# A change to a kernel

A Trainium2 kernel in raw Bass. Each change is traced through the code before it is run; then its result is given, and at the end why.

## The inputs

From the reference program:

~~~python
kernel_name = 'mk_adj_ffn_d1_adj_r2_2343b5'
~~~

The reference program's inputs, by name, type and shape:

~~~text
x: float32 [2048, 512]
adj: float32 [2048, 2048]
L0_gnn_W: float32 [8, 512, 64]
L0_gnn_a1: float32 [8, 64]
L0_gnn_a2: float32 [8, 64]
L0_gnn_W1: float32 [256, 512]
L0_gnn_b1: float32 [256]
L0_gnn_W2: float32 [128, 256]
L0_gnn_b2: float32 [128]
L0_gnn_W3: float32 [256, 128]
L0_gnn_b3: float32 [256]
L0_gnn_W4: float32 [512, 256]
L0_gnn_b4: float32 [512]
L0_ffn_gate_W: float32 [512, 8]
L0_ffn_gate_b: float32 [8]
L0_ffn_expert_W: float32 [8, 512, 512]
L0_ffn_expert_b: float32 [8, 512]
~~~

## The kernel

This version passes the check below. Parts that the changes do not touch are left out, as marked.

~~~python
from contextlib import ExitStack
import concourse.bass as bass
from concourse import mybir
ALU = mybir.AluOpType
ACT = mybir.ActivationFunctionType
AX = mybir.AxisListType
F32 = mybir.dt.float32
F32R = mybir.dt.float32r
BF16 = mybir.dt.bfloat16
RMAX = bass.bass_isa.ReduceOp.max
P = 128
N = 2048
F = 512
H = 8
D = 64
DX = D + 1
NT = N // P
KF = F // P
CH = 512
NC = N // CH
TC = CH // P
E = 8
PARTS = 3
# ... lines 24 to 26 left out
ALPHA = 0.2
# ... lines 28 to 33 left out
STEEP = float(2 ** 64)
def layer_kernel(nc, x, adj_t, w, a1, a2, w1, b1, w2, b2, w3, b3, w4, b4,
                 gate_w, gate_b, expert_w, expert_b, ident, head_pick, before, route, prefix, out):
    with ExitStack() as whole:
        def sb(stack, name, shape, dt=F32, side=None):
            return stack.enter_context(nc.sbuf_tensor(name, shape, dt, side=side))
        def ps(stack, name, shape, dt=F32):
            return stack.enter_context(nc.psum_tensor(name, shape, dt))
        def sem(name):
            return whole.enter_context(nc.semaphore(name))
        id_sb = sb(whole, "id_sb", [P, P])
# ... lines 45 to 49 left out
        sums_kept = ExitStack()
        num = sb(sums_kept, "num", [P, NT, H, DX], side="right")
        colsum = sb(sums_kept, "colsum", [P, H, DX], side="right")
        attention = ExitStack()
        scale = sb(attention, "scale", [P, NT, H, 2])
        adj_bf = sb(attention, "adj_bf", [P, 2, NT, CH], BF16)
        steep_d = sb(attention, "steep_d", [P, NT, H])
# ... lines 57 to 62 stand in the diff
            xt_hi = sb(st, "xt_hi", [P, 2, KF, CH], F32R)
            xt_lo = sb(st, "xt_lo", [P, 2, KF, CH], F32R)
            xn = sb(st, "xn", [P, TC, F])
            adj_in2 = sb(st, "adj_in2", [P, 2, CH])
# ... lines 67 to 72 left out
            wa_hi = sb(st, "wa_hi", [P, KF, 2 * H], F32R)
            wa_lo = sb(st, "wa_lo", [P, KF, 2 * H], F32R)
            stats = sb(st, "stats", [P, NT, 6])
            mv = sb(st, "mv", [P, NT, 2])
# ... lines 77 to 99 stand in the diff
                    def load(k):
                        sp.dma_start(xs[:, k * TC:(k + 1) * TC, :], x_tiles[:, k * TC:(k + 1) * TC, :]).then_inc(x_in[k], 16)
                    load(0)
                    sp.dma_start(w_raw[:], w.rearrange("(k p) c -> p k c", p=P)).then_inc(w_in, 16)
                    sp.dma_start(id_sb[:], ident).then_inc(id_in, 16)
                    sp.dma_start(a_in[:, 0, :], a1.partition_broadcast(P)).then_inc(a_in_s, 16)
# ... lines 106 to 112 stand in the diff
                        sp.dma_start((adj_in, adj_in2)[j % 2][:], adj_tiles[:, j * 2:(j + 1) * 2, 0:CH]).then_inc(a0_in[j % 2], 16)
                @block.gpsimd
                def _(pool):
                    pool.memset(half[:], -0.5).then_inc(half_done, 1)
                    pool.memset(eps[:], LN_EPS).then_inc(half_done, 1)
                    pool.memset(num[:, :, :, D:DX], 1.0).then_inc(ones_done, 1)
                    pool.memset(colsum[:, :, D:DX], float(N)).then_inc(ones_done, 1)
                    pool.wait_ge(half_done, 2)
                    def deviation(k):
                        mine = rstd[:, k * TC:(k + 1) * TC]
                        pool.wait_ge(mean_done, TC * (k + 1))
                        pool.tensor_tensor(mine, mv[:, k * TC:(k + 1) * TC, 1], eps[:], ALU.add).then_inc(var_done, 1)
                        pool.wait_ge(var_done, k + 1)
                        pool.tensor_tensor(mine, mine, half[:], ALU.pow).then_inc(rstd_done, 1)
# ... lines 127 to 129 left out
                    for i in range(2):
                        pool.tensor_tensor(wa_prod[:, i], w_raw[:], a_in[:, i:i + 1, :].broadcast_to([P, KF, F]), ALU.mult).then_inc(wa_step, 1)
                        if i == 0:
                            deviation(1)
                    for k in range(2, NC):
                        deviation(k)
# ... lines 136 to 141 stand in the diff
                        dve.wait_ge(x_in[k], 16)
                        tiles = range(k * TC, (k + 1) * TC)
                        for t in tiles:
# ... lines 145 to 148 left out
                    def normalise(k):
# ... lines 150 to 152 left out
                        for u in range(TC):
                            t = k * TC + u
                            dve.tensor_scalar(xn[:, u, :], xs[:, t, :], mv[:, t, 0:1], rstd[:, t:t + 1], ALU.subtract, ALU.mult).then_inc(xn_done, 1)
# ... lines 156 to 188 left out
                    dve.wait_ge(wa_sum, 2)
                    dve.tensor_copy(wa_hi[:], wa[:]).then_inc(wa_cut, 1)
                    dve.wait_ge(wa_cut, 1)
                    dve.tensor_tensor(wa_lo[:], wa[:], wa_hi[:].bitcast(F32), ALU.subtract).then_inc(wa_cut, 1)
                    statistics(2)
                    for k in range(1, NC):
                        cut_lo(k)
                        if k + 1 < NC:
                            normalise(k + 1)
                        if k + 2 < NC:
                            statistics(k + 2)
# ... lines 200 to 205 stand in the diff
                    act.activation(w_hi[:], w_raw[:], ACT.Copy).then_inc(whi_done, 1)
                    def cut_hi(k):
                        for f in range(KF):
                            act.wait_ge(xt_done, k * KF + f + 1)
                            act.activation(xt_hi[:, k % 2, f, :], p_x[:, f, :], ACT.Copy).then_inc(xhi_done, 1)
                    def wh_copy(k, tiles):
                        for u in tiles:
                            t = k * TC + u
                            act.wait_ge(wh_done, t + 1)
                            act.activation(num[:, t, :, 0:D], p_wh[:, u % 2, :].rearrange("p (h d) -> p h d", h=H), ACT.Copy).then_inc(wh_out, 1)
                    def rows_copy(k):
                        here = slice(k * CH, (k + 1) * CH)
                        act.wait_ge(rows_done, k + 1)
                        act.activation(rows[:, here], p_rows[:], ACT.Copy).then_inc(rows_out, 1)
                        act.wait_ge(rows_out, k + 1)
                        act.activation(s_rows3[0:H, here], rows[0:H, here], ACT.Copy).then_inc(p1_s, 1)
# ... lines 222 to 227 stand in the diff
                        if k:
                            second_part(k - 1)
                            rows_copy(k)
# ... lines 231 to 243 stand in the diff
                    def turn(k):
                        for u in range(TC):
                            pe.wait_ge(xn_done, k * TC + u + 1)
                            for f in range(KF):
                                mm = pe.transpose(p_x[:, f, u * P:(u + 1) * P],
                                                  xn[:, u, f * P:(f + 1) * P], id_sb[:])
                                if u == TC - 1:
                                    mm.then_inc(xt_done, 1)
                    def wh(k, tiles):
                        for u in tiles:
                            if k * TC + u >= 2:
                                pe.wait_ge(wh_out, k * TC + u - 1)
                            for f in range(KF):
# ... lines 257 to 259 left out
                                mm = pe.matmul(p_wh[:, u % 2, :], lo, w_hi[:, f, :], start=False, stop=(f == KF - 1))
                            mm.then_inc(wh_done, 1)
                    def logits(k):
                        if k:
                            pe.wait_ge(rows_out, k)
                        for n, (l, r) in enumerate([(wa_hi, xt_hi), (wa_hi, xt_lo), (wa_lo, xt_hi)]):
                            for f in range(KF):
                                mm = pe.matmul(p_rows[:], l[:, f, :], r[:, k % 2, f, :], start=(n + f == 0), stop=(n == 2 and f == KF - 1))
                        mm.then_inc(rows_done, 1)
                    turn(0)
                    pe.wait_ge(wlo_done, 1)
                    for k in range(NC):
                        pe.wait_ge(xlo_done, (k + 1) * KF)
                        if k:
                            logits(k)
# ... lines 275 to 304 stand in the diff
                    for b in range(2):
                        ahead_of(tt * 2 + b + 1, 1 - b)
                        behind(tt * 2 + b, b)
# ... lines 308 to 310 left out
            with nc.Block() as block:
                @block.sync
                def _(sp):
                    for q in range(0, 96, 32):
                        sp.dma_start(s_rows3[q + H:q + H + 1, 0:N - CH], s_rows3[q:q + 1, CH:N]).then_inc(shift_s, 16)
# ... lines 316 to 324 stand in the diff
                    mm.then_inc(cs_done, 1)
# ... lines 326 to 384 stand in the diff
            m1 = sb(st, "m1", [P, NG, JG, CH], BF16)
            m0 = sb(st, "m0", [P, RB, JG, CH], BF16)
            sums = sb(st, "sums", [P, 2, TC, 2, DX])
            parts = sb(st, "parts", [P, TC // 2, 2, PARTS, DX])
            fill = sb(st, "fill", [P, P], BF16)
            empty = sb(st, "empty", [P, TC])
            p_acc = ps(st, "p_acc", [P, TC, CH])
            p_s = ps(st, "p_s", [P, 2, CH])
            adj_in_s, conv_done = sem("adj_in_s"), sem("conv_done")
            s_ready, relu_done, m1_ready, m1_used, m0_ready = (
                sem("s_ready"), sem("relu_done"), sem("m1_ready"), sem("m1_used"), sem("m0_ready"))
            tiles_done, acc_read, sums_used, scaled, fill_s = (
                sem("tiles_done"), sem("acc_read"), sem("sums_used"), sem("scaled"), sem("fill_s"))
# ... lines 398 to 403 stand in the diff
                        with eng.Fori(0, H // 2) as hh:
                            for hb in range(2):
                                body((cc * 2 + cb) * H + hh * 2 + hb, cc * 2 + cb, hh * 2 + hb, hb, cb)
            with nc.Block() as block:
                @block.sync
                def _(sp):
                    for c in range(1, NC):
                        with sp.Fori(0, NT // 2) as j:
                            sp.wait_ge(conv_done, (c - 1) * (NT // 2) + 1 + j)
                            sp.dma_start(adj_in[:], adj_tiles[:, bass.ds(j * 2, 2), c * CH:(c + 1) * CH]).then_inc(adj_in_s, 16)
                @block.gpsimd
                def _(pool):
# ... lines 416 to 444 stand in the diff
                        for h in range(H):
                            if c < NC - 1:
# ... lines 447 to 453 stand in the diff
                    def evacuate(n):
                        act.wait_ge(parts_used, n + 1)
                        for i in range(HALF):
                            act.wait_ge(tiles_done, n * HT + TC + i + 1)
                            act.activation(parts[:, i].rearrange("p m k d -> p (m k d)"), p_acc[:, i, 0:DXX], ACT.Copy).then_inc(acc_copied, 1)
                    def body(n, c, h, hb, cb):
# ... lines 460 to 472 left out
                def _(dve):
                    dve.sem_inc(m0_ready, NG)
                    dve.memset(fill[:], 0.0).then_inc(fill_s, 1)
                    def evacuate(n, hb):
                        dve.wait_ge(sums_used, n + 1)
                        for i in range(HALF, TC):
                            dve.wait_ge(tiles_done, n * HT + TC + i + 1)
                            dve.tensor_reduce(sums[:, 1 - hb, i], p_acc[:, i, 0:DXX].rearrange("p (m k d) -> p m d k", m=2, k=PARTS),
                                              AX.X, ALU.add).then_inc(acc_read, 1)
                    def body(n, c, h, hb, cb):
                        dve.wait_ge(conv_done, c * (NT // 2) + 1)
                        for g in range(NG):
# ... lines 485 to 488 left out
                            dve.wait_ge(m1_ready, n * NG + g + 1)
                            dve.tensor_tensor(m0[:, g % RB], edges, m1[:, g], ALU.subtract).then_inc(m0_ready, 1)
                            if g == 0:
# ... lines 492 to 497 stand in the diff
                    pe.sem_inc(tiles_done, TC)
                    pe.matmul(p_s[:, 0, :], pick[:, 0, :], s_rows3[:, 0:CH], start=True, stop=True).then_inc(s_ready, 1)
                    pe.wait_ge(fill_s, 1)
                    for i in range(TC):
                        pe.matmul(p_acc[:, i, :], fill[:], fill[:, 0:1].broadcast_to([P, CH]), start=True, stop=True).then_inc(tiles_done, 1)
                    def body(n, c, h, hb, cb):
                        for g in range(NG):
                            if g == 1:
                                pe.wait_ge(relu_done, n * NG * JG + 2 * NG * JG)
                                pe.matmul(p_s[:, 1 - hb, :], pick[:, bass.ds(h + 1, 1), :].rearrange("p a c -> p (a c)"),
                                          s_rows3[:, bass.ds(c * CH, CH)], start=True, stop=True).then_inc(s_ready, 1)
                            pe.wait_ge(m1_ready, n * NG + g + 1)
                            for i in range(TC):
# ... lines 511 to 515 left out
                                for j in range(JG):
                                    mm = pe.matmul(p_acc[:, i, 0:DXX // 2], m1[:, g, j, i * P:(i + 1) * P],
# ... lines 518 to 521 left out
                            for i in range(TC):
                                for j in range(JG):
                                    mm = pe.matmul(p_acc[:, i, DXX // 2:DXX], m0[:, g % RB, j, i * P:(i + 1) * P],
# ... lines 525 to 539 left out
        with ExitStack() as st:
# ... lines 541 to 546 left out
            h_sb = sb(st, "h_sb", [P, 2, TC, F])
# ... lines 548 to 558 left out
            half = sb(st, "half2", [P, TC])
# ... lines 560 to 565 left out
            half_s, rden_s, h_out, min_s = sem("half_s"), sem("rden_s"), sem("h_out"), sem("min_s")
            exp_s, enc_s, gr_out, g_turned = sem("exp_s"), sem("enc_s"), sem("gr_out"), sem("g_turned")
# ... lines 568 to 573 left out
            raw, at = {}, 0
# ... lines 575 to 580 left out
            def choose(dve, tiles, gt, eq):
                count = tiles.stop - tiles.start
                mine = scores[:, tiles]
# ... lines 584 to 600 left out
            def heads_out(eng, c):
                mine = num[:, c * TC:(c + 1) * TC]
# ... lines 603 to 607 left out
            with nc.Block() as block:
# ... lines 609 to 628 left out
                def _(pool):
# ... lines 630 to 640 left out
                    def deviation(c):
                        pool.wait_ge(mean_s, TC * (c + 1))
                        pool.tensor_tensor(rstd[:], mv[:, :, 1], eps[:], ALU.add).then_inc(var_s, 1)
                        pool.wait_ge(var_s, c + 1)
                        pool.tensor_tensor(rstd[:], rstd[:], half[:], ALU.pow).then_inc(rstd_s, 1)
                    steps([(-1, heads), (0, residual), (1, deviation)])
                @block.vector
                def _(dve):
                    def inverse(c):
                        if c:
                            dve.wait_ge(h_out, c)
                        dve.reciprocal(rden[:], num[:, c * TC:(c + 1) * TC, :, D]).then_inc(rden_s, 1)
                        if c == 0:
                            heads_out(dve, c)
                    def negative(c):
                        dve.wait_ge(h_out, c + 1)
# ... lines 657 to 662 stand in the diff
                                dve.wait_ge(raw_hi, i + 1)
                                dve.tensor_tensor(cut[name][1][:], raw[name], cut[name][0][:].bitcast(F32), ALU.subtract).then_inc(raw_lo, 1)
                    def elu(c):
                        dve.wait_ge(exp_s, 2 * c + 2)
                        dve.scalar_tensor_tensor(h_sb[:, c % 2], e_sb[:], -1.0, h_sb[:, c % 2], ALU.add, ALU.add).then_inc(enc_s, 1)
                    def enc_lo(c):
                        for f in range(KF):
                            dve.wait_ge(e_hi, c * KF + f + 1)
                            dve.tensor_tensor(et_lo[:, f, :], p_t[:, f, :], et_hi[:, f, :].bitcast(F32), ALU.subtract).then_inc(e_lo, 1)
                    def hidden_lo(c, first, slots):
                        for n, slot in enumerate(slots, first):
                            dve.wait_ge(y_act, c * 10 + 2 * n + 2)
                            dve.tensor_tensor(y_lo[:, slot, :], y_f[:, slot, :], y_hi[:, slot, :].bitcast(F32), ALU.subtract).then_inc(y_cut, 1)
# ... lines 676 to 713 left out
                def _(act):
                    def cut_weights(c):
                        if c == 0:
                            for i, (name, src, k, m_) in enumerate(layers):
                                act.wait_ge(raw_in[i], 16)
                                act.activation(cut[name][0][:], raw[name], ACT.Copy).then_inc(raw_hi, 1)
                            act.wait_ge(b_in, 64)
# ... lines 721 to 727 stand in the diff
                            act.activation(et_hi[:, f, :], p_t[:, f, :], ACT.Copy).then_inc(e_hi, 1)
                    hidden = [(0, b1_sb[:, 0:1], 0), (1, b1_sb[:, 1:2], 1), (2, b2_sb[:, 0:1], 0),
                              (0, b3_sb[:, 0:1], 0), (1, b3_sb[:, 1:2], 1)]
                    def relu(c, which):
                        for n in which:
                            bank, bias, slot = hidden[n]
                            act.wait_ge(mm_done, c * 9 + (5 if n == 3 else n + 1))
                            act.activation(y_f[:, slot, :], p_m[:, bank, :], ACT.Relu, bias=bias).then_inc(y_act, 1)
                            act.activation(y_hi[:, slot, :], p_m[:, bank, :], ACT.Relu, bias=bias).then_inc(y_act, 1)
                    def norm_hi(c):
                        for f in range(KF):
                            act.wait_ge(turned2, c * KF + f + 1)
                            act.activation(et_hi[:, f, :], p_t[:, f, :], ACT.Copy).then_inc(n_hi, 1)
                    def rows_out(c):
# ... lines 742 to 750 left out
                def _(pe):
                    def product(dst, name, o, k, hi, lo):
                        w_h, w_l = cut[name]
                        for n, (l, r) in enumerate([(w_h, hi), (w_l, hi), (w_h, lo)]):
                            for f in range(k):
                                mm = pe.matmul(dst, l[:, f, o * P:(o + 1) * P], r[:, f, :], start=(n + f == 0), stop=(n == 2 and f == k - 1))
                        return mm
                    def turn(src, done):
                        for f in range(KF):
                            for i in range(TC):
                                mm = pe.transpose(p_t[:, f, i * P:(i + 1) * P], src[:, i, f * P:(f + 1) * P], id_sb[:])
# ... lines 762 to 784 left out
                    def layer4(c):
# ... lines 786 to 789 left out
                        for i in range(TC):
                            for n, (l, r) in enumerate([(y_hi, w_h), (y_hi, w_l), (y_lo, w_h)]):
                                for f in range(2):
                                    mm = pe.matmul(p_m[:, i, :], l[:, f, i * P:(i + 1) * P], r[:, f, :],
# ... lines 794 to 800 left out
                    def gate(c):
                        pe.wait_ge(n_lo, (c + 1) * KF)
                        w_h, w_l = cut["gate"]
                        for n, (l, r) in enumerate([(w_h, et_hi), (w_l, et_hi), (w_h, et_lo)]):
                            for f in range(KF):
                                mm = pe.matmul(p_m[0:E, 3, :], l[:, f, :], r[:, f, :], start=(n + f == 0), stop=(n == 2 and f == KF - 1))
                        mm.then_inc(g_done, 1)
                    def turn_scores(c):
                        pe.wait_ge(gr_out, c + 1)
                        for i in range(TC):
                            mm = pe.transpose(p_m[:, 3, i * E:(i + 1) * E], g_rows[:, i * P:(i + 1) * P], id_sb[0:E, 0:E])
# ... lines 812 to 815 left out
        with ExitStack() as st:
# ... lines 817 to 823 left out
            iota_bf = sb(st, "iota_bf", [P, P], BF16)
            tile_t_bf = sb(st, "tile_t_bf", [P, NT], BF16)
            rest_bf = sb(st, "rest_bf", [P, 2 * NT], BF16)
# ... lines 827 to 851 left out
            one_r = eb_bc[:, E // 2:, :].rearrange("p e f -> p (e f)").bitcast(BF16).rearrange("p (t r) -> p t r", t=2 * NT)
# ... lines 853 to 858 left out
            eb_in, sc_step, ex2_s, ewhi_s, ewlo_s = sem("eb_in"), sem("sc_step"), sem("ex2_s"), sem("ewhi_s"), sem("ewlo_s")
            prefix_done, node_done, q_scaled, ids_done = sem("prefix_done"), sem("node_done"), sem("q_scaled"), sem("ids_done")
            xg_in = [sem(f"xg_in{r}") for r in range(XR)]
            turned3, xthi_s, xtlo_s, y_done, y_s = sem("turned3"), sem("xthi_s"), sem("xtlo_s"), sem("y_done"), sem("y_s")
            y_out = [sem(f"y_out{r}") for r in range(XR)]
            GB = E
# ... lines 865 to 871 stand in the diff
                    for r in range(XR):
                        body(k * XR + r, k, r, False)
                for r in range(XR):
                    body(NS - XR + r, NS // XR - 1, r, r == XR - 1)
            with nc.Block() as block:
                @block.sync
                def _(sp):
                    sp.wait_ge(xn2_out, 16 * NC)
                    sp.dma_start(route_sb[:], route).then_inc(route_in, 16)
                    sp.wait_ge(node_done, 1)
                    for e in range(E):
                        sp.dma_start(eb_bc[:, e, :], expert_b[e].partition_broadcast(P)).then_inc(eb_in, 16)
                    def body(s, k, r, last):
                        sp.wait_ge(y_s, s + 1 + XR)
# ... lines 886 to 931 left out
                def _(dve):
                    steps = [0]
                    def step(ins):
                        steps[0] += 1
                        ins.then_inc(sc_step, 1)
                        dve.wait_ge(sc_step, steps[0])
# ... lines 938 to 963 left out
                    step(dve.tensor_reduce(base[:, 0, :], cmp_e, AX.X, ALU.add))
                    step(dve.tensor_scalar(base[:, 1, :], base[:, 0, :], float(P), None, ALU.mult))
                    step(dve.tensor_tensor(pos_e[:], ahead[:, 0:NT, :], base[:, 1:2, :].broadcast_to([P, NT, E]), ALU.add))
                    step(dve.tensor_tensor(pos_e[:], pos_e[:], sel[:], ALU.mult))
                    step(dve.tensor_reduce(pos[:, 1, :], pos_e[:], AX.X, ALU.max))
                    step(dve.tensor_reduce(pos[:, 0, :], pos_e[:], AX.X, ALU.add))
                    step(dve.tensor_tensor(pos[:, 0, :], pos[:, 0, :], pos[:, 1, :], ALU.subtract))
                    by_node = pos[:].rearrange("p a t -> p (a t)")
                    step(dve.tensor_tensor(ge, by_node.unsqueeze(2).broadcast_to([P, 2 * NT, NS + 1]),
                                           bound.unsqueeze(1).broadcast_to([P, 2 * NT, NS + 1]), ALU.is_ge))
                    step(dve.tensor_reduce(tile_no[:], ge, AX.X, ALU.add))
                    step(dve.scalar_tensor_tensor(rest_bf[:], tile_no[:], -float(P), by_node, ALU.mult, ALU.add))
                    step(dve.tensor_tensor(own_q, ge[:, :, 0:NS], ge[:, :, 1:NS + 1], ALU.subtract))
                    assert steps[0] == AT_Q
# ... lines 978 to 985 stand in the diff
                    step(dve.tensor_reduce(begun, cmp_s, AX.X, ALU.add))
                    step(dve.tensor_scalar(slot_e[:], begun, -1.0, None, ALU.add))
                    cut_lo(DVE_CUTS[0])
                    dve.wait_ge(node_done, 1)
                    step(dve.tensor_copy(ahead[:].rearrange("p t e -> p (t e)")[:, 0:2 * NS], p_r[:, 256:256 + 2 * NS]))
                    by_slot = ahead[:].rearrange("p t e -> p (t e)")[:, 0:2 * NS].rearrange("p (a s) -> p a s", a=2)
                    dve.scalar_tensor_tensor(ids[:], by_slot[:, 1, :], float(P), by_slot[:, 0, :], ALU.mult, ALU.add).then_inc(ids_done, 1)
                    for e in DVE_CUTS[1:]:
                        cut_lo(e)
                    def lo(s, r):
                        dve.wait_ge(xthi_s, s + 1)
                        dve.tensor_tensor(xt_lo[:, r, :], p_t[:, r, :], xt_hi[:, r, :].bitcast(F32), ALU.subtract).then_inc(xtlo_s, 1)
# ... lines 998 to 1023 left out
                    for t in range(NT):
                        for a in range(2):
# ... lines 1026 to 1029 left out
                            dve.scalar_tensor_tensor(x2[:, t, :], back[:, i % GB, :], wts[:, a, t:t + 1], x2[:, t, :],
                                                     ALU.mult, ALU.add).then_inc(mixed, 1)
                @block.tensor
                def _(pe):
                    pe.wait_ge(small_in, 48)
                    pe.wait_ge(sc_step, AT_SEL)
                    counts = p_r[:, 0:(NT + 1) * E].rearrange("p (t e) -> p t e", e=E)
                    pe.matmul(counts, prefix_sb[:, 0, :], sel_bf[:], start=True, stop=False, skip_group_check=True)
                    for t in range(NT):
                        mm = pe.matmul(counts[:, t + 1:, :], prefix_sb[:, 1, :], sel_bf[:, t:t + 1, :].broadcast_to([P, NT - t, E]),
# ... lines 1040 to 1047 stand in the diff
                    def turn(k, r):
                        pe.wait_ge(xg_in[r], k * 16 + 16)
                        for f in range(KF):
                            mm = pe.transpose(p_t[:, r, f * P:(f + 1) * P], xg[:, r, f * P:(f + 1) * P], id_sb[:])
                        mm.then_inc(turned3, 1)
                    def body(s, k, r, last):
                        if not last:
                            turn(k + (r + 1) // XR, (r + 1) % XR)
                        e = pe.value_load(slot_e[0:1, bass.ds(s, 1)], min_val=0, max_val=E - 1)
                        pe.wait_ge(xtlo_s, s + 1)
                        pe.wait_ge(y_s, s + 1)
                        for f in range(KF):
# ... lines 1060 to 1063 left out
                            mm = pe.matmul(p_y[:, r, :], lo, w_h, start=False, stop=(f == KF - 1))
# ... lines 1065 to 1070 left out
def kernel(x, adj, L0_gnn_W, L0_gnn_a1, L0_gnn_a2, L0_gnn_W1, L0_gnn_b1, L0_gnn_W2, L0_gnn_b2, L0_gnn_W3, L0_gnn_b3,
# ... lines 1072 to 1076 left out
    head_pick = np.zeros((96, H + 1, P), np.float32)
# ... lines 1078 to 1080 left out
    by_p = lambda row: np.broadcast_to(row.astype(np.float32), (P, row.size))
    route = np.concatenate([by_p(np.arange(P) - P), by_p(P * np.arange(NS + 1)), by_p(np.arange(NT)),
                            np.arange(P, dtype=np.float32)[:, None]], axis=1)
    prefix = np.concatenate([np.triu(np.ones((P, P)), 1), np.ones((P, P))], axis=1).astype(ml_dtypes.bfloat16)
    arrays = {
        "x": np.asarray(x),
        "adj_t": np.asarray(adj).T,
        "w": np.asarray(L0_gnn_W).transpose(1, 0, 2).reshape(F, H * D),
        "a1": np.asarray(L0_gnn_a1).reshape(-1), "a2": np.asarray(L0_gnn_a2).reshape(-1),
        "w1": np.asarray(L0_gnn_W1).T, "b1": np.asarray(L0_gnn_b1).reshape(-1, P).T,
        "w2": np.asarray(L0_gnn_W2).T, "b2": np.asarray(L0_gnn_b2).reshape(-1, P).T,
        "w3": np.asarray(L0_gnn_W3).T, "b3": np.asarray(L0_gnn_b3).reshape(-1, P).T,
        "w4": np.asarray(L0_gnn_W4).T, "b4": np.asarray(L0_gnn_b4),
# ... lines 1094 to 1100 stand in the diff
    nc = bacc.Bacc("TRN2", target_bir_lowering=False, num_devices=1)
    feeds, aps = {}, []
    for name, a in arrays.items():
        a = np.ascontiguousarray(a)
# ... lines 1105 to 1110 left out
~~~

## The check

Each version is built for the chip and then run in the instruction-level simulator with its race detector on. The run must end, and the outputs must be finite and agree with the reference within bounds. A version can fail by a data race, a semaphore race, a deadlock, NaN or inf, wrong values, a read of memory that it has not written, or a refusal by the build. The simulator fills memory that was never written with NaN and refuses most reads of bytes that still belong to an earlier tile. The race detector takes semaphore waits and drains, with what follows from them, as order. Queue order serves between TensorE's matmuls and transposes, except in the row-tile case below; on another engine it does not order a compute instruction's write after an earlier compute instruction's read, whatever the distance. It also counts as data races, when nothing orders them, two engines on one PSUM bank and 32-partition quadrant, reads included; two matmuls from different row tiles of one tiling mode into one bank and quadrant; and two Pool instructions in which different Q7 cores both read or both write the same 16 partitions, the cores being counted from each operand's start partition. A wait on an engine's compute instruction covers its earlier compute instructions. Most reads of SBUF or PSUM bytes last written under another tensor's name are refused, padding included.

## Change 1, to the kernel above

~~~diff
--- before.py
+++ after.py
@@ -57,6 +57,14 @@
         s_rows3 = sb(attention, "s_rows3", [96, N], BF16)
         pick = sb(attention, "pick", [96, H + 1, P], BF16)
         adj_in = sb(attention, "adj_in", [P, 2, CH])
+        prep = ExitStack()
+        sd = sb(prep, "sd", [P, NT, 2 * H], side="right")
+        dmax = sb(prep, "dmax", [P, H], side="right")
+        dtop = sb(prep, "dtop", [P, H], side="right")
+        ex = sb(prep, "ex", [P, 2, NT, H], side="right")
+        q = sb(prep, "q", [P, NT, H], side="right")
+        m = sb(prep, "m", [P, NT, H], side="right")
+        arg = sb(prep, "arg", [P, NT, H, 2], side="right")
         rows = adj_bf[0:2 * H, 1].rearrange("p t i -> p (t i)").bitcast(F32)[:, 0:N]
         with ExitStack() as st:
             xs = sb(st, "xs", [P, NT, F])
@@ -77,23 +85,25 @@
             rstd = sb(st, "rstd", [P, NT])
             half = sb(st, "half", [P, TC])
             eps = sb(st, "eps", [P, TC])
-            pick_in = sb(st, "pick_in", [96, (H + 1) * P])
             rest = sb(st, "rest", [H, CH])
             part2 = sb(st, "part2", [H, CH], BF16)
             p_x = ps(st, "p_x", [P, KF, CH])
             p_wh = ps(st, "p_wh", [P, 2, F])
             p_rows = ps(st, "p_rows", [2 * H, CH])
+            p_sd = ps(st, "p_sd", [P, NT, 2 * H])
             id_in, w_in, a_in_s = sem("id_in"), sem("w_in"), sem("a_in_s")
             x_in = [sem(f"x_in{k}") for k in range(NC)]
             stat_done, zero_s, p1_s, rest_s, p2_s = sem("stat_done"), sem("zero_s"), sem("p1_s"), sem("rest_s"), sem("p2_s")
             a0_in, a0_read = [sem("a0_in0"), sem("a0_in1")], sem("a0_read")
             whi_done, wlo_done, wa_step, wa_cut = sem("whi_done"), sem("wlo_done"), sem("wa_step"), sem("wa_cut")
-            wa_sum, pick_s, pickb_s = sem("wa_sum"), sem("pick_s"), sem("pickb_s")
+            wa_sum, pick_s = sem("wa_sum"), sem("pick_s")
             half_done, var_done, mean_done, rstd_done, xn_done = (
                 sem("half_done"), sem("var_done"), sem("mean_done"), sem("rstd_done"), sem("xn_done"))
             xt_done, xhi_done, xlo_done = sem("xt_done"), sem("xhi_done"), sem("xlo_done")
             wh_done, wh_out, rows_done, rows_out = sem("wh_done"), sem("wh_out"), sem("rows_done"), sem("rows_out")
             ones_done = sem("ones_done")
+            sd_done, sd_out, dmax_done, dtop_done = sem("sd_done"), sem("sd_out"), sem("dmax_done"), sem("dtop_done")
+            arg_done, m_step, ex_done, scale_done = sem("arg_done"), sem("m_step"), sem("ex_done"), sem("scale_done")
             with nc.Block() as block:
                 @block.sync
                 def _(sp):
@@ -106,7 +116,7 @@
                     sp.dma_start(a_in[:, 1, :], a2.partition_broadcast(P)).then_inc(a_in_s, 16)
                     for k in range(1, NC):
                         load(k)
-                    sp.dma_start(pick_in[:], head_pick).then_inc(pick_s, 16)
+                    sp.dma_start(pick[:].rearrange("p h c -> p (h c)"), head_pick).then_inc(pick_s, 16)
                     for j in range(NT // 2):
                         if j >= 2:
                             sp.wait_ge(a0_read, j - 1)
@@ -136,6 +146,8 @@
                     for j in range(NT // 2):
                         pool.wait_ge(a0_in[j % 2], 16 * (j // 2 + 1))
                         pool.tensor_scalar(adj_bf[:, 0, j * 2:(j + 1) * 2, :], (adj_in, adj_in2)[j % 2][:], 0.0, None, ALU.is_gt).then_inc(a0_read, 1)
+                    pool.wait_ge(dmax_done, 1)
+                    pool.partition_all_reduce(dtop[:], dmax[:], P, RMAX).then_inc(dtop_done, 1)
                 @block.vector
                 def _(dve):
                     def statistics(k):
@@ -200,6 +212,20 @@
                         if k == 1:
                             cut_rows(0)
                         cut_rows(k)
+                    dve.wait_ge(sd_done, 1)
+                    dve.tensor_copy(sd[:], p_sd[:]).then_inc(sd_out, 1)
+                    dve.wait_ge(sd_out, 1)
+                    dve.tensor_reduce(dmax[:], sd[:, :, H:2 * H].rearrange("p t h -> p h t"), AX.X, ALU.max).then_inc(dmax_done, 1)
+                    dve.tensor_scalar(steep_d[:], sd[:, :, H:2 * H], STEEP, None, ALU.mult).then_inc(m_step, 1)
+                    dve.wait_ge(dtop_done, 1)
+                    top = dtop[:].rearrange("p (a h) -> p a h", a=1).broadcast_to([P, NT, H])
+                    dve.tensor_tensor(ex[:, 0], sd[:, :, H:2 * H], top, ALU.subtract).then_inc(arg_done, 1)
+                    dve.tensor_tensor(q[:], sd[:, :, 0:H], top, ALU.add).then_inc(m_step, 1)
+                    dve.wait_ge(m_step, 2)
+                    dve.scalar_tensor_tensor(m[:], q[:], ALPHA, q[:], ALU.mult, ALU.max).then_inc(m_step, 1)
+                    dve.wait_ge(m_step, 3)
+                    dve.tensor_tensor(arg[:, :, :, 0], q[:], m[:], ALU.subtract).then_inc(m_step, 1)
+                    dve.scalar_tensor_tensor(arg[:, :, :, 1], q[:], ALPHA, m[:], ALU.mult, ALU.subtract).then_inc(m_step, 1)
                 @block.scalar
                 def _(act):
                     act.wait_ge(w_in, 16)
@@ -222,6 +248,13 @@
                     def second_part(k):
                         act.wait_ge(rest_s, 4 * k + 2)
                         act.activation(s_rows3[32:32 + H, k * CH:(k + 1) * CH], part2[:], ACT.Copy).then_inc(p2_s, 1)
+                    def exponentials():
+                        act.wait_ge(arg_done, 1)
+                        act.activation(ex[:, 1], ex[:, 0], ACT.Exp, scale=ALPHA).then_inc(ex_done, 1)
+                        act.wait_ge(ex_done, 1)
+                        act.activation(ex[:, 0], ex[:, 0], ACT.Exp).then_inc(ex_done, 1)
+                        act.wait_ge(m_step, 5)
+                        act.activation(scale[:], arg[:], ACT.Exp).then_inc(scale_done, 1)
                     cut_hi(0)
                     act.wait_ge(zero_s, 1)
                     for k in range(NC):
@@ -231,13 +264,14 @@
                         wh_copy(k, (0, 1))
                         if k + 1 < NC:
                             cut_hi(k + 1)
+                        if k == NC - 1:
+                            second_part(k)
+                            exponentials()
                         wh_copy(k, (2, 3))
                         if k == 0:
                             rows_copy(k)
                         if k == 1:
                             act.wait_ge(pick_s, 16)
-                            act.activation(pick[:], pick_in[:].rearrange("p (h c) -> p h c", h=H + 1), ACT.Copy).then_inc(pickb_s, 1)
-                    second_part(NC - 1)
                 @block.tensor
                 def _(pe):
                     pe.wait_ge(id_in, 16)
@@ -275,30 +309,25 @@
                         wh(k, (0, 1))
                         if k + 1 < NC:
                             turn(k + 1)
+                        else:
+                            pe.wait_ge(rows_out, NC)
+                            for t in range(NT):
+                                mm = pe.transpose(p_sd[:, t, :], rows[:, t * P:(t + 1) * P], id_sb[0:2 * H, 0:2 * H])
+                            mm.then_inc(sd_done, 1)
                         wh(k, (2, 3))
                         if k == 0:
                             pe.wait_ge(wa_cut, 2)
                             logits(k)
         uv = sb(attention, "uv", [P, NT, H, 2, PARTS, DX], BF16)
         with ExitStack() as st:
-            sd = sb(st, "sd", [P, NT, 2 * H])
-            dmax = sb(st, "dmax", [P, H])
-            dtop = sb(st, "dtop", [P, H])
-            ex = sb(st, "ex", [P, 2, NT, H])
-            q = sb(st, "q", [P, NT, H])
-            m = sb(st, "m", [P, NT, H])
-            arg = sb(st, "arg", [P, NT, H, 2])
             ones = sb(st, "ones", [P, P])
             wgt = sb(st, "wgt", [P, 2, 2, 2, H, DX])
-            p_sd = ps(st, "p_sd", [P, NT, 2 * H])
             p_cs = ps(st, "p_cs", [P, F])
-            sd_done, sd_out, dmax_done, dtop_done = sem("sd_done"), sem("sd_out"), sem("dmax_done"), sem("dtop_done")
-            arg_done, m_step, ex_done, scale_done = sem("arg_done"), sem("m_step"), sem("ex_done"), sem("scale_done")
             shift_s = sem("shift_s")
             ones_s, cs_done, cs_out = sem("ones_s"), sem("cs_done"), sem("cs_out")
             wgt_done, cut1, rest1, cut2, cut3 = sem("wgt_done"), sem("cut1"), sem("rest1"), sem("cut2"), sem("cut3")
-            def part(t, i):
-                return uv[:, bass.ds(t, 1), :, :, i, :].rearrange("p a h s d -> p s (a h) d")
+            def part(t, s, i):
+                return uv[:, bass.ds(t, 1), :, s, i, :].rearrange("p a h d -> p (a h) d")
             def skewed(eng, ahead_of, behind):
                 ahead_of(0, 0)
                 with eng.Fori(0, NT // 2 - 1) as tt:
@@ -316,9 +345,6 @@
                     sp.wait_ge(shift_s, 48)
                 @block.tensor
                 def _(pe):
-                    for t in range(NT):
-                        mm = pe.transpose(p_sd[:, t, :], rows[:, t * P:(t + 1) * P], id_sb[0:2 * H, 0:2 * H])
-                    mm.then_inc(sd_done, 1)
                     pe.wait_ge(ones_s, 1)
                     for t in range(NT):
                         mm = pe.matmul(p_cs[:], ones[:], num[:, t, :, 0:D], start=(t == 0), stop=(t == NT - 1))
@@ -326,59 +352,42 @@
                 @block.vector
                 def _(dve):
                     dve.memset(ones[:], 1.0).then_inc(ones_s, 1)
-                    dve.wait_ge(sd_done, 1)
-                    dve.tensor_copy(sd[:], p_sd[:]).then_inc(sd_out, 1)
-                    dve.wait_ge(sd_out, 1)
-                    dve.tensor_reduce(dmax[:], sd[:, :, H:2 * H].rearrange("p t h -> p h t"), AX.X, ALU.max).then_inc(dmax_done, 1)
-                    dve.tensor_scalar(steep_d[:], sd[:, :, H:2 * H], STEEP, None, ALU.mult).then_inc(m_step, 1)
-                    dve.wait_ge(dtop_done, 1)
-                    top = dtop[:].rearrange("p (a h) -> p a h", a=1).broadcast_to([P, NT, H])
-                    dve.tensor_tensor(ex[:, 0], sd[:, :, H:2 * H], top, ALU.subtract).then_inc(arg_done, 1)
-                    dve.tensor_tensor(q[:], sd[:, :, 0:H], top, ALU.add).then_inc(m_step, 1)
-                    dve.wait_ge(m_step, 2)
-                    dve.scalar_tensor_tensor(m[:], q[:], ALPHA, q[:], ALU.mult, ALU.max).then_inc(m_step, 1)
-                    dve.wait_ge(m_step, 3)
-                    dve.tensor_tensor(arg[:, :, :, 0], q[:], m[:], ALU.subtract).then_inc(m_step, 1)
-                    dve.scalar_tensor_tensor(arg[:, :, :, 1], q[:], ALPHA, m[:], ALU.mult, ALU.subtract).then_inc(m_step, 1)
-                    dve.sem_inc(rest1, 2)
-                    dve.sem_inc(cut3, 2)
+                    dve.sem_inc(rest1, 4)
+                    dve.sem_inc(cut3, 4)
                     def rest_of(t, b):
-                        dve.wait_ge(cut1, t + 1)
-                        dve.wait_ge(cut3, t + 1)
-                        dve.tensor_tensor(wgt[:, b, 1], wgt[:, b, 0], part(t, 0), ALU.subtract).then_inc(rest1, 1)
+                        for s in range(2):
+                            dve.wait_ge(cut1, 2 * t + s + 1)
+                            dve.wait_ge(cut3, 2 * t + s + 1)
+                            dve.tensor_tensor(wgt[:, b, 1, s], wgt[:, b, 0, s], part(t, s, 0), ALU.subtract).then_inc(rest1, 1)
                     def third_of(t, b):
-                        dve.wait_ge(cut2, t + 1)
-                        dve.tensor_tensor(part(t, 2), wgt[:, b, 1], part(t, 1), ALU.subtract).then_inc(cut3, 1)
+                        for s in range(2):
+                            dve.wait_ge(cut2, 2 * t + s + 1)
+                            dve.tensor_tensor(part(t, s, 2), wgt[:, b, 1, s], part(t, s, 1), ALU.subtract).then_inc(cut3, 1)
                     skewed(dve, rest_of, third_of)
                 @block.gpsimd
                 def _(pool):
-                    pool.wait_ge(dmax_done, 1)
-                    pool.partition_all_reduce(dtop[:], dmax[:], P, RMAX).then_inc(dtop_done, 1)
-                    pool.wait_ge(ex_done, 2)
                     with pool.Fori(0, NT // 2) as tt:
                         for b in range(2):
-                            t = tt * 2 + b
-                            pool.wait_ge(rest1, t + 1)
-                            pool.tensor_tensor(wgt[:, b, 0], num[:, bass.ds(t, 1), :, :].broadcast_to([P, 2, H, DX]),
-                                               ex[:, :, bass.ds(t, 1), :].rearrange("p s a h -> p s (a h)").unsqueeze(3).broadcast_to([P, 2, H, DX]),
-                                               ALU.mult).then_inc(wgt_done, 1)
+                            for s in range(2):
+                                t = tt * 2 + b
+                                pool.wait_ge(rest1, 2 * t + s + 1)
+                                pool.tensor_tensor(wgt[:, b, 0, s], num[:, bass.ds(t, 1), :, :].rearrange("p a h d -> p (a h) d"),
+                                                   ex[:, s, bass.ds(t, 1), :].rearrange("p a h -> p (a h)").unsqueeze(2).broadcast_to([P, H, DX]),
+                                                   ALU.mult).then_inc(wgt_done, 1)
                 @block.scalar
                 def _(act):
-                    act.wait_ge(arg_done, 1)
-                    act.activation(ex[:, 1], ex[:, 0], ACT.Exp, scale=ALPHA).then_inc(ex_done, 1)
-                    act.wait_ge(ex_done, 1)
-                    act.activation(ex[:, 0], ex[:, 0], ACT.Exp).then_inc(ex_done, 1)
-                    act.wait_ge(m_step, 5)
-                    act.activation(scale[:], arg[:], ACT.Exp).then_inc(scale_done, 1)
                     def first_of(t, b):
-                        act.wait_ge(wgt_done, t + 1)
-                        act.activation(part(t, 0), wgt[:, b, 0], ACT.Copy).then_inc(cut1, 1)
+                        for s in range(2):
+                            act.wait_ge(wgt_done, 2 * t + s + 1)
+                            act.activation(part(t, s, 0), wgt[:, b, 0, s], ACT.Copy).then_inc(cut1, 1)
                     def second_of(t, b):
-                        act.wait_ge(rest1, t + 3)
-                        act.activation(part(t, 1), wgt[:, b, 1], ACT.Copy).then_inc(cut2, 1)
+                        for s in range(2):
+                            act.wait_ge(rest1, 2 * t + s + 5)
+                            act.activation(part(t, s, 1), wgt[:, b, 1, s], ACT.Copy).then_inc(cut2, 1)
                     skewed(act, first_of, second_of)
                     act.wait_ge(cs_done, 1)
                     act.activation(colsum[:, :, 0:D], p_cs[:].rearrange("p (h d) -> p h d", h=H), ACT.Copy).then_inc(cs_out, 1)
+        prep.close()
         RB = 2
         HT = NG * TC
         with ExitStack() as st:
@@ -398,6 +407,29 @@
             acc_copied, parts_used = sem("acc_copied"), sem("parts_used")
             DXX = 2 * PARTS * DX
             HALF = TC // 2
+            def scale_head(eng, n, c, h, hb):
+                half = sums[:, hb, 0:HALF]
+                eng.wait_ge(sums_used, n + 2)
+                eng.wait_ge(acc_copied, HALF * n + 2 * HALF)
+                eng.tensor_tensor(half, parts[:, :, :, 0, :], parts[:, :, :, 1, :], ALU.add).then_inc(scaled, 1)
+                eng.wait_ge(scaled, 5 * n + 1)
+                eng.tensor_tensor(half, half, parts[:, :, :, 2, :], ALU.add).then_inc(parts_used, 1)
+                eng.wait_ge(parts_used, n + 3)
+                eng.wait_ge(acc_read, HALF * n + 2 * HALF)
+                eng.tensor_tensor(sums[:, hb], sums[:, hb],
+                                   scale[:, c * TC:(c + 1) * TC, h, :].unsqueeze(3).broadcast_to([P, TC, 2, DX]),
+                                   ALU.mult).then_inc(scaled, 1)
+                mine = num[:, c * TC:(c + 1) * TC, h, :]
+                eng.wait_ge(scaled, 5 * n + 2)
+                eng.tensor_tensor(mine, sums[:, hb, :, 0, :], sums[:, hb, :, 1, :], ALU.add).then_inc(scaled, 1)
+                eng.wait_ge(scaled, 5 * n + 3)
+                eng.tensor_scalar(empty[:], num[:, c * TC:(c + 1) * TC, h, D], 0.0, None, ALU.is_equal).then_inc(scaled, 1)
+                eng.wait_ge(scaled, 5 * n + 4)
+                mean = sums[:, hb, :, 0, :]
+                eng.tensor_tensor(mean, colsum[:, h:h + 1, :].broadcast_to([P, TC, DX]),
+                                   empty[:].unsqueeze(2).broadcast_to([P, TC, DX]), ALU.mult).then_inc(scaled, 1)
+                eng.wait_ge(scaled, 5 * n + 5)
+                eng.tensor_tensor(mine, mine, mean, ALU.add).then_inc(sums_used, 1)
             def heads(eng, body):
                 with eng.Fori(0, NC // 2) as cc:
                     for cb in range(2):
@@ -416,29 +448,6 @@
                     pool.sem_inc(conv_done, 1)
                     pool.sem_inc(sums_used, 3)
                     pool.sem_inc(parts_used, 2)
-                    def scale_head(n, c, h, hb):
-                        half = sums[:, hb, 0:HALF]
-                        pool.wait_ge(sums_used, n + 2)
-                        pool.wait_ge(acc_copied, HALF * n + 2 * HALF)
-                        pool.tensor_tensor(half, parts[:, :, :, 0, :], parts[:, :, :, 1, :], ALU.add).then_inc(scaled, 1)
-                        pool.wait_ge(scaled, 5 * n + 1)
-                        pool.tensor_tensor(half, half, parts[:, :, :, 2, :], ALU.add).then_inc(parts_used, 1)
-                        pool.wait_ge(parts_used, n + 3)
-                        pool.wait_ge(acc_read, HALF * n + 2 * HALF)
-                        pool.tensor_tensor(sums[:, hb], sums[:, hb],
-                                           scale[:, c * TC:(c + 1) * TC, h, :].unsqueeze(3).broadcast_to([P, TC, 2, DX]),
-                                           ALU.mult).then_inc(scaled, 1)
-                        mine = num[:, c * TC:(c + 1) * TC, h, :]
-                        pool.wait_ge(scaled, 5 * n + 2)
-                        pool.tensor_tensor(mine, sums[:, hb, :, 0, :], sums[:, hb, :, 1, :], ALU.add).then_inc(scaled, 1)
-                        pool.wait_ge(scaled, 5 * n + 3)
-                        pool.tensor_scalar(empty[:], num[:, c * TC:(c + 1) * TC, h, D], 0.0, None, ALU.is_equal).then_inc(scaled, 1)
-                        pool.wait_ge(scaled, 5 * n + 4)
-                        mean = sums[:, hb, :, 0, :]
-                        pool.tensor_tensor(mean, colsum[:, h:h + 1, :].broadcast_to([P, TC, DX]),
-                                           empty[:].unsqueeze(2).broadcast_to([P, TC, DX]), ALU.mult).then_inc(scaled, 1)
-                        pool.wait_ge(scaled, 5 * n + 5)
-                        pool.tensor_tensor(mine, mine, mean, ALU.add).then_inc(sums_used, 1)
                     for c in range(NC):
                         if c >= 1 and c < NC - 1:
                             pool.wait_ge(m0_ready, c * H * NG + NG)
@@ -447,7 +456,8 @@
                                 pool.wait_ge(adj_in_s, (c * H + 1 + h) * 16)
                                 pool.tensor_scalar(adj_bf[:, (c + 1) % 2, h * 2:(h + 1) * 2, :], adj_in[:], 0.0, None,
                                                    ALU.is_gt).then_inc(conv_done, 1)
-                            scale_head(h + c * H, c, h, h % 2)
+                            if c * H + h < NC * H - 1:
+                                scale_head(pool, c * H + h, c, h, h % 2)
                 @block.scalar
                 def _(act):
                     act.sem_inc(relu_done, 2 * NG * JG)
@@ -492,6 +502,8 @@
                                 evacuate(n, hb)
                     heads(dve, body)
                     evacuate(NC * H, 0)
+                    dve.wait_ge(sums_used, NC * H + 2)
+                    scale_head(dve, NC * H - 1, NC - 1, H - 1, (H - 1) % 2)
                 @block.tensor
                 def _(pe):
                     pe.sem_inc(m1_used, NG)
@@ -657,6 +669,9 @@
                         if c:
                             dve.wait_ge(enc_s, c)
                         dve.tensor_scalar(e_sb[:], h_sb[:, c % 2], 0.0, None, ALU.min).then_inc(min_s, 1)
+                        if c == 0:
+                            dve.wait_ge(min_s, 1)
+                            dve.tensor_scalar(h_sb[:, c % 2], h_sb[:, c % 2], 0.0, None, ALU.max).then_inc(exp_s, 1)
                     def cut_weights(c):
                         if c == 0:
                             for i, (name, src, k, m_) in enumerate(layers):
@@ -721,7 +736,8 @@
                     def exp(c):
                         act.wait_ge(min_s, c + 1)
                         act.activation(e_sb[:], e_sb[:], ACT.Exp).then_inc(exp_s, 1)
-                        act.activation(h_sb[:, c % 2], h_sb[:, c % 2], ACT.Relu).then_inc(exp_s, 1)
+                        if c:
+                            act.activation(h_sb[:, c % 2], h_sb[:, c % 2], ACT.Relu).then_inc(exp_s, 1)
                     def enc_hi(c):
                         for f in range(KF):
                             act.wait_ge(turned, c * KF + f + 1)
@@ -865,7 +881,7 @@
             route_in = sem("route_in")
             back_in = [sem(f"back_in{i}") for i in range(GB)]
             mixed, out_s = sem("mixed"), sem("out_s")
-            AT_SEL, AT_PR, AT_Q, AT_R = 9, 11, 26, 29
+            AT_SEL, AT_PR, AT_Q, AT_R = 9, 11, 26, 30
             DVE_CUTS = (2, 5, 7)
             def slot_tiles(eng, body):
                 with eng.Fori(0, NS // XR - 1) as k:
@@ -978,8 +994,10 @@
                     for a in range(2):
                         at = slice(a * NT, (a + 1) * NT)
                         step(dve.tensor_tensor(one_q[:, at, 1, :], own_q[:, at, :], tile_t_bf[:].unsqueeze(2).broadcast_to([P, NT, NS]), ALU.mult))
-                    step(dve.tensor_tensor(one_r, iota_bf[:].unsqueeze(1).broadcast_to([P, 2 * NT, P]),
-                                           rest_bf[:].unsqueeze(2).broadcast_to([P, 2 * NT, P]), ALU.is_equal))
+                    for a in range(2):
+                        at = slice(a * NT, (a + 1) * NT)
+                        step(dve.tensor_tensor(one_r[:, at, :], iota_bf[:].unsqueeze(1).broadcast_to([P, NT, P]),
+                                               rest_bf[:, at].unsqueeze(2).broadcast_to([P, NT, P]), ALU.is_equal))
                     assert steps[0] == AT_R
                     step(dve.tensor_tensor(cmp_s, base[:, 1:2, :].broadcast_to([P, NS, E]), bound[:, 0:NS].unsqueeze(2).broadcast_to([P, NS, E]), ALU.is_le))
                     begun = col[:].rearrange("p a t -> p (a t)")[:, 0:NS]
@@ -1040,8 +1058,9 @@
                                        start=False, stop=(t == NT - 1), skip_group_check=True)
                     mm.then_inc(prefix_done, 1)
                     pe.wait_ge(q_scaled, 1)
-                    pe.wait_ge(sc_step, AT_R)
                     for i in range(2 * NT):
+                        if i % NT == 0:
+                            pe.wait_ge(sc_step, AT_R - 1 + i // NT)
                         mm = pe.matmul(p_r[:, 256:256 + 2 * NS], one_r[:, i, :], one_q[:, i].rearrange("p a s -> p (a s)"),
                                        start=(i == 0), stop=(i == 2 * NT - 1))
                     mm.then_inc(node_done, 1)
@@ -1094,7 +1113,7 @@
         "gate_w": np.asarray(L0_ffn_gate_W), "gate_b": np.asarray(L0_ffn_gate_b),
         "expert_w": np.asarray(L0_ffn_expert_W), "expert_b": np.asarray(L0_ffn_expert_b),
         "ident": np.eye(P, dtype=np.float32),
-        "head_pick": head_pick.reshape(96, (H + 1) * P),
+        "head_pick": head_pick.reshape(96, (H + 1) * P).astype(ml_dtypes.bfloat16),
         "before": np.tril(np.ones((E, E), np.float32), -1).reshape(-1),
         "route": route, "prefix": prefix,
     }
~~~

### Trace

1. The hunks in order.
 - `prep` stack on the right: `sd`, `dmax`, `dtop`, `ex`, `q`, `m`, `arg`. `pick_in` and `pickb_s` go; `p_sd` and eight semaphores move into stage 1.
 - `pick` is loaded by DMA from a bf16 `head_pick`.
 - Pool's all-reduce, the DVE chain to `arg`, ACT's exponentials and PE's `rows` transposes move into block 1; `second_part(3)` moves earlier.
 - Stage 2 is split over `s`, with new counts on `rest1`, `cut1`, `cut2`, `cut3`, `wgt_done`; `prep.close()` follows.
 - `scale_head` takes an engine; head 31 moves to DVE.
 - At c=0 the relu of `h_sb` moves to DVE, incrementing `exp_s`.
 - `one_r` is built in two steps, AT_R becomes 30, and PE's wait is split.

2. Space. The prep tensors take 1024+32+32+1024+512+512+1024 = 4160 B, and `pick_in` released 4608 B. Stage 2 holds the same bytes as before, on the other side. Prep, then `colsum` and `num` close in stack order on the right. PSUM: `p_x` 4 banks, `p_wh` 2, `p_rows` 1, `p_sd` 1 KiB in the eighth. Is something else resident? Stage 1 then fills exactly 8 banks, and no PSUM tensor is printed at the outer level. It fits, with `p_sd` in its own bank.

3. `pick`: destination [96, 1152] bf16, source bf16 from `astype(ml_dtypes.bfloat16)`, so no cast on the SP queue, and `prefix` already enters as that dtype. ACT still runs `act.wait_ge(pick_s, 16)` at k=1, and PE reads `pick` two blocks later. The old copy rounded to bf16 too, so values agree.

4. Could the moved transposes deadlock? PE at k=3: `logits(3)`, `wh(3,(0,1))`, `pe.wait_ge(rows_out, NC)`, 16 transposes, `wh(3,(2,3))`. `rows_out` 4 comes from `rows_copy(3)`, issued on ACT at the head of k=3 behind `second_part(2)`; it needs `rows_done` 4 from `logits(3)`, issued already. ACT then does `wh_copy(3,(0,1))`, fed by the preceding `wh`, and `second_part(3)`, waiting `rest_s` 14 from DVE's `cut_rows(3)`. The inside of `cut_rows` is left out; its visible inputs are `rows` and the parts ACT has already issued. `wh(3,(2,3))` waits `wh_out` 13 and 14, and `wh_copy(3,(0,1))` brings 14. No cycle.

5. `exponentials()` waits `arg_done`. DVE reaches it through `sd_done` (PE, ahead of its last `wh`), `dmax_done`, and Pool's `dtop_done`. Pool arrives after eight adjacency conversions, fed by SP with waits `a0_read` j-1. None of these needs ACT's last `wh_copy`. The chain completes.

6. Data order in that chain. `rows` is `adj_bf[0:16, 1]`; Pool converts into `adj_bf[:, 0]`, other bytes. `tensor_copy` of `p_sd` waits `sd_done`; PE afterwards writes `p_wh`, and ACT reads `p_wh`, other banks. `m_step` counts 1 steep, 2 q, 3 m, 4 and 5 arg, matching waits 2, 3 and 5. `ex[:, 0]` is overwritten after `ex_done` 1. The removed `pool.wait_ge(ex_done, 2)` in block 2 is covered by the block boundary, the same boundary that carries `num` from ACT to PE. Pool operands all start at partition 0, so core ownership agrees.

7. Stage 2 shapes: `part(t, s, i)` is [P,8,65], as are `wgt[:, b, 0, s]`, the rearranged `num` slice, and `ex[:, s, t]` unsqueezed and broadcast. Fine.

8. Stage 2 counts. `rest1` and `cut3` begin at 4.
 - t=0,s=0: Pool waits 1; ACT waits `wgt_done` 1; DVE waits `cut1` 1, `cut3` 1, makes `rest1` 5; `second_of` waits 5; `third_of` waits `cut2` 1, makes `cut3` 5.
 - t=2,s=0: Pool waits `rest1` 5, the rest of (0,0), whose DVE instruction had waited for ACT's read of the same buffer. `rest_of(2)` waits `cut3` 5, so `wgt[:, 0, 1, 0]` is free.
 - t=15,s=1: Pool waits 32 = 4+28, rest of (13,1); `second_of` waits 36 = 4+32, the last.
 Skew order on DVE is rest 0, rest 1, third 0, rest 2: third 0 precedes the rest that needs it. ACT has the matching order. Every reuse closes.

9. Head 31 on DVE. `evacuate(32, 0)` waits `sums_used` 33 (3+30) and writes `sums[:, 1]`, the slot hb=1 reads. Then `sums_used` ≥ 34 = 3+31, meaning Pool's head 30 is finished. `acc_copied` ≥ 66 = 33×2 and `acc_read` ≥ 66 = 33×2. `scaled` stands at 155; the first add makes 156 = 5·31+1. `parts_used`: 2+31 = 33 lets ACT's `evacuate(32)` run, then DVE makes 34 = n+3.

10. Could two engines' increments of `scaled` mix? Pool's last `sums_used` add was issued after its wait on `scaled` 155, and DVE waited for that add. All of Pool's increments are behind, and Pool skips n=31. `empty`, `sums` and `num` follow the same order.

11. ELU. For c=0 `exp_s` gets 1 from DVE's max and 1 from ACT's Exp; `elu(0)` waits 2. Could `exp(1)` supply one instead? It waits `min_s` 2, from `negative(1)`, which waits `enc_s` 1, from `elu(0)`. It cannot. The max overwrites `h_sb` after `min_s` 1, so the min has read it. For c=1, 2+2 = 4, as waited.

12. Routing steps. 26, two `one_q` steps to 28, two `one_r` steps to 29 and 30; the assert holds. PE at i=0 waits 29, at i=16 waits 30. Does DVE touch `p_r` during PE's early start? The step between reads `iota_bf` and `rest_bf`; the `p_r` copy waits `node_done`. `eb_bc` is overwritten by SP only after `node_done`. Left-out waits that name AT_R move with it.

13. Weighing. No hunk leaves an unordered access or an unreachable count. The riskiest new access is DVE taking over `sums`, `empty` and `scaled` from Pool for head 31, closed by `dve.wait_ge(sums_used, NC * H + 2)`. Next is the early `p_sd` work, closed by `pe.wait_ge(rows_out, NC)` and `sd_done`. The forecast is a clean run, with residual doubt in the unprinted `cut_rows` and routing lines.

Verdict before the run: it passes the check (chance of passing: 88 in 100).

### Result

The version passed the check.

## Why change 1 passed

A near version failed with a semaphore race:

~~~text
SemaphoreRace: DVE (I-2708) increments semaphore 161:scaled from 155 to 156 and is not ordered after Pool (I-1756)'s wait for it >= 152, which can be met by Pool (I-1754) (incremented it to 152) and also by this update: on hardware the wait may pass after either.
~~~

From that version to this one:

~~~diff
--- before.py
+++ after.py
@@ -503,4 +503,5 @@
                     heads(dve, body)
                     evacuate(NC * H, 0)
+                    dve.wait_ge(sums_used, NC * H + 2)
                     scale_head(dve, NC * H - 1, NC - 1, H - 1, (H - 1) % 2)
                 @block.tensor
~~~

The easiest break is the hand-over of head 31 from Pool to DVE. Pool now stops at `c * H + h < NC * H - 1`, and DVE runs `scale_head(dve, NC * H - 1, ...)`, so `scaled`, which Pool alone used to raise, now has a second incrementer. Pool's head 30 waits for `scaled` 151 to 155 (5·30+1 to 5·30+5).

Inside `scale_head`, DVE's own `eng.wait_ge(sums_used, n + 2)` asks for 33 = 3+30, which shows only heads 0 to 29 finished. Its wait for `acc_copied` 66 reaches further. ACT's `evacuate(32)` needs `parts_used` 33, which comes from head 30's second add, issued after Pool's wait for 151. Pool's waits from 152 on stay open.

The message names exactly this: DVE's step from 155 to 156 is not ordered after Pool's wait for >= 152, so that wait could be met by either engine's update.

The added `dve.wait_ge(sums_used, NC * H + 2)` asks for 34 = 3+31. That value needs head 30's last add, which Pool issues after its wait for `scaled` 155. All of Pool's waits on `scaled` are then past. The rule, from the check and the message, is that an increment able to meet a wait that did not count it must be ordered after that wait or after the increments that the wait counted.

The trace in hindsight. Steps 9 and 10 decided it. They recount 34 = 3+31, `scaled` at 155 and 156 = 5·31+1, and place Pool's last wait before DVE's first increment. Step 4 rested partly on the left-out inside of `cut_rows`, and step 12 on unprinted waits that may name AT_R. The pass settles both doubts for the simulator, along with the early `p_sd` work, the counts split over `s`, and the space. It settles nothing about the chip.

To carry over. When the last trip of a loop moves to another engine together with its step semaphore, check that the new engine first waits for a count that can be reached only after the old engine's final wait on that semaphore, or only after the increments that this final wait counts. A wait inherited from the moved body, here `n + 2`, may fall one trip short.
